# A change to a kernel

A Trainium2 kernel in Tile for eight cores. Each change is traced through the code before it is run; then its result is given, and at the end why.

## The inputs

From the reference program:

~~~python
kernel_name = 'mk_seq_preln_d1_jaxref_r4_85541d'
_drawn_inputs = setup_float32
def setup_float32(seed: int=0):
    np.random.seed(seed)
    _w = jnp.asarray
    def _L0_attn_setup():
        import jax, jax.numpy as jnp
        import numpy as np
        B, T, D, H = (64, 128, 256, 256)
        key = jax.random.key(0)
        k1, k2, k3 = jax.random.split(key, 3)
        scale = 0.02
        return {'x': jax.random.normal(k1, (B, T, D), dtype=jnp.float32), 'Wi': jax.random.normal(k2, (H, D), dtype=jnp.float32) * scale, 'bi': jnp.zeros((H,), dtype=jnp.float32), 'Wh': jax.random.normal(k3, (H, H), dtype=jnp.float32) * scale, 'bh': jnp.zeros((H,), dtype=jnp.float32)}
    _L0_attn_in = _L0_attn_setup()
    def _L0_ffn_setup():
        import jax, jax.numpy as jnp
        import numpy as np
        B, T, D = (4, 512, 256)
        H, DH, E, SEL = (8, 64, 5, 2)
        def _topk_mask(logits, k):
            _, idx = jax.lax.top_k(logits, k)
            return jnp.sum(jax.nn.one_hot(idx, logits.shape[-1], dtype=logits.dtype), axis=-2)
        key = jax.random.key(0)
        ks = jax.random.split(key, 7)
        s = 0.02
        x = jax.random.normal(ks[0], (B, T, D), dtype=jnp.float32)
        Wq = jax.random.normal(ks[1], (D, H * DH), dtype=jnp.float32) * s
        Wk = jax.random.normal(ks[2], (D, H * DH), dtype=jnp.float32) * s
        Ws = jax.random.normal(ks[3], (D, H * E), dtype=jnp.float32) * s
        Wd = jax.random.normal(ks[4], (D, H * E), dtype=jnp.float32) * s
        Wv = jax.random.normal(ks[5], (E, D, DH), dtype=jnp.float32) * s
        Wo = jax.random.normal(ks[6], (E, DH, D), dtype=jnp.float32) * s
        return {'x': x, 'Wq': Wq, 'Wk': Wk, 'Ws': Ws, 'Wd': Wd, 'Wv': Wv, 'Wo': Wo}
    _L0_ffn_in = _L0_ffn_setup()
    _d = {'L0_attn_x': _L0_attn_in['x'], 'L0_attn_Wi': _L0_attn_in['Wi'], 'L0_attn_bi': _L0_attn_in['bi'], 'L0_attn_Wh': _L0_attn_in['Wh'], 'L0_attn_bh': _L0_attn_in['bh'], 'L0_ffn_Wq': _L0_ffn_in['Wq'], 'L0_ffn_Wk': _L0_ffn_in['Wk'], 'L0_ffn_Ws': _L0_ffn_in['Ws'], 'L0_ffn_Wd': _L0_ffn_in['Wd'], 'L0_ffn_Wv': _L0_ffn_in['Wv'], 'L0_ffn_Wo': _L0_ffn_in['Wo']}
    _x0 = _d['L0_attn_x']
    _d['L0_attn_x'] = jax.random.normal(jax.random.fold_in(jax.random.key(0), 1), (2, 2048, 256), dtype=_x0.dtype)
    del _x0
    return _d
def setup_float32(seed=0):
    import zlib
    import numpy as np
    out = dict(_drawn_inputs(seed))
    spreads = {'L0_attn_bi': (0.0, 0.1), 'L0_attn_bh': (0.0, 0.1)}
    factors = {'L0_ffn_Wq': 8.0,
     'L0_ffn_Wk': 8.0,
     'L0_ffn_Ws': 7.448,
     'L0_ffn_Wd': 5.795,
     'L0_ffn_Wv': 2.752,
     'L0_ffn_Wo': 2.773}
    for name, (base, spread) in spreads.items():
        noise = np.random.default_rng([zlib.crc32(name.encode()), seed]).standard_normal(out[name].shape)
        drawn = base * np.exp(spread * noise) if base else spread * noise
        out[name] = jnp.asarray(drawn.astype(out[name].dtype))
    for name, factor in factors.items():
        out[name] = (out[name] * factor).astype(out[name].dtype)
    return out
def setup_inputs():
    return {k: jnp.asarray(v).astype(jnp.bfloat16) for k, v in setup_float32(0).items()}
~~~

## The kernel

This version passes the check below. Parts that the changes do not touch are left out, as marked.

~~~python
import ml_dtypes
import numpy as np
import concourse.bass as bass
from concourse import mybir
ACT = mybir.ActivationFunctionType
OP = mybir.AluOpType
AX = mybir.AxisListType
ET = mybir.EngineType
F32 = mybir.dt.float32
I32 = mybir.dt.int32
BF = mybir.dt.bfloat16
NH = 8
ROUNDS = 8
NBF = 5
COLS = ((0, 136), (136, 264), (264, 392), (392, 520))
ALL8 = [list(range(8))]
PV_EARLY = {12: 4, 15: 4}
PV_AT = 17
PV_RATE, PV_LATE = 4, 4.4
V0_AT, V1_AT = 25, 38
H_TOL = 2e-3
SUM_LO, SUM_HI = 1e-25, 1e30
QK_MAX = 5120.0
RING = 12
def input_shard_spec():
    return {}
def exact_path(tc, ins, out):
    nc = tc.nc
    V, S, G, P = nc.vector, nc.scalar, nc.gpsimd, nc.tensor
# ... lines 30 to 33 left out
    of = out[:, :, :].rearrange("b t d -> (b t) d")
    x2_d = nc.dram_tensor("fb_x2", [4096, 256], F32)
# ... lines 36 to 38 left out
    ):
        identf = k.tile([128, 128], F32, name="f_identf")
        identb = k.tile([128, 128], BF, name="f_identb")
        nc.sync.dma_start(out=identf[:], in_=identf_d[:, :])
        nc.sync.dma_start(out=identb[:], in_=identb_d[:, :])
        eps = k.tile([128, 1], F32, name="f_eps")
        V.memset(eps[:], 1e-5)
        H = k.tile([128, 2, 2, 2048], F32, name="f_h")
        QT = k.tile([128, 4, 4096], BF, name="f_q")
        KT = k.tile([128, 4, 4096], BF, name="f_k")
        VV = k.tile([128, 32, 8, 64], BF, name="f_v")
        MO = k.tile([128, 32, 40], F32, name="f_mo")
        wq = k.tile([128, 2, 1024], BF, name="f_wq")
        nc.sync.dma_start(out=wq[:, :, 0:512], in_=ins["L0_ffn_Wq"][:, :].rearrange("(a p) d -> p a d", p=128))
        nc.sync.dma_start(out=wq[:, :, 512:1024], in_=ins["L0_ffn_Wk"][:, :].rearrange("(a p) d -> p a d", p=128))
        wvb = k.tile([128, 2, 320], BF, name="f_wv")
# ... lines 55 to 57 left out
        wgb = t.tile([128, 2, 80], BF, name="f_wgb")
        wg = k.tile([128, 2, 80], F32, name="f_wg")
# ... lines 60 to 62 left out
        wo = k.tile([128, 3, 256], BF, name="f_wo")
# ... lines 64 to 66 left out
        wT = k.tile([128, 2, 2, 256], F32, name="f_wT")
        bias = k.tile([128, 2], F32, name="f_bias")
        bb = t.tile([128, 2, 2], BF, name="f_bb")
# ... lines 70 to 73 left out
        def layer_norm(dst, src):
            st = t.tile([128, 6], F32, name="f_st")
            mv = t.tile([128, 2], F32, name="f_mv")
            V.bn_stats(st[:], src)
            V.bn_aggr(mv[:], st[:])
            rs = t.tile([128, 1], F32, name="f_rs")
            S.activation(rs[:], mv[:, 1:2], ACT.Sqrt, bias=eps[:, 0:1])
            V.reciprocal(rs[:], rs[:])
            V.tensor_scalar(dst, src, mv[:, 0:1], rs[:, 0:1], OP.subtract, OP.mult)
        with tc.psum_pool(name="fp", bufs=1) as ps:
            for i, n in enumerate(("L0_attn_Wi", "L0_attn_Wh")):
                wb = t.tile([128, 2, 256], BF, name="f_wb")
                nc.sync.dma_start(out=wb[:], in_=ins[n][:, :].rearrange("(a p) d -> p a d", p=128))
                m = ps.tile([128, 2, 256], BF, name="f_m")
# ... lines 88 to 91 left out
            with tc.For_i(0, 16, 1) as n:
                for b in range(2):
                    xt = t.tile([128, 256], BF, name="f_xt")
                    xv = ins["L0_attn_x"][b, :, :].rearrange("(n p) d -> n p d", p=128)
                    nc.sync.dma_start(out=xt[:], in_=xv[bass.ds(n, 1), :, :].squeeze(0))
                    xn = t.tile([128, 256], F32, name="f_xn")
                    layer_norm(xn[:], xt[:])
                    tr = ps.tile([128, 2, 128], F32, name="f_tr")
                    for a in range(2):
                        P.transpose(tr[:, a, :], xn[:, a * 128:(a + 1) * 128], identf[:])
                    xT = t.tile([128, 2, 128], F32, name="f_xT")
                    V.tensor_copy(xT[:], tr[:])
                    xi = ps.tile([128, 2, 128], F32, name="f_xi")
# ... lines 105 to 111 left out
            hc = k.tile([128, 2, 2], F32, name="f_hc")
            hz = k.tile([128, 2, 2], F32, name="f_hz")
            V.memset(hc[:], 0.0)
            with tc.For_i(0, 256, 1) as i:
                xin = t.tile([128, 2, 2, 8], F32, name="f_xin")
                V.tensor_copy(xin[:], H[:, :, :, bass.ds(i * 8, 8)])
                for u in range(8):
                    r = ps.tile([128, 2, 2], F32, name="f_r")
# ... lines 120 to 127 left out
            with tc.For_i(0, 16, 1) as n:
                for b in range(2):
                    xt = t.tile([128, 256], BF, name="f_xt")
                    xv = ins["L0_attn_x"][b, :, :].rearrange("(n p) d -> n p d", p=128)
                    nc.sync.dma_start(out=xt[:], in_=xv[bass.ds(n, 1), :, :].squeeze(0))
                    hs = t.tile([128, 2, 128], F32, name="f_hs")
                    V.tensor_copy(hs[:], H[:, :, b, bass.ds(n * 128, 128)])
                    tr = ps.tile([128, 2, 128], F32, name="f_tr")
                    for a in range(2):
                        P.transpose(tr[:, a, :], hs[:, a, :], identf[:])
                    x2 = t.tile([128, 256], F32, name="f_x2")
# ... lines 139 to 141 left out
                    xn = t.tile([128, 256], F32, name="f_xn")
                    layer_norm(xn[:], x2[:])
                    tr2 = ps.tile([128, 2, 128], F32, name="f_tr")
                    for a in range(2):
                        P.transpose(tr2[:, a, :], xn[:, a * 128:(a + 1) * 128], identf[:])
                    xT = t.tile([128, 2, 128], F32, name="f_xT")
                    V.tensor_copy(xT[:], tr2[:])
                    xTb = t.tile([128, 2, 128], BF, name="f_xTb")
                    V.tensor_copy(xTb[:], tr2[:])
                    for p in range(4):
                        for which, dst in ((0, QT), (1, KT)):
                            m = ps.tile([128, 128], F32, name="f_xi")
# ... lines 154 to 157 left out
                    lg = ps.tile([128, 80], F32, name="f_m")
                    for a in range(2):
                        P.matmul(lg[:], xT[:, a, :], wg[:, a, :], start=a == 0, stop=a == 1)
                    gl = t.tile([128, 16, 5], F32, name="f_gl")
                    V.tensor_copy(gl[:].rearrange("p g e -> p (g e)"), lg[:])
                    cmp = t.tile([128, 16, 5, 5], F32, name="f_cmp")
# ... lines 164 to 171 left out
                    mk = t.tile([128, 16, 5], F32, name="f_mk")
# ... lines 173 to 176 left out
                    sg = t.tile([128, 8, 5], F32, name="f_sg")
# ... lines 178 to 180 left out
                    xvp = ps.tile([128, 320], F32, name="f_r")
                    for a in range(2):
                        P.matmul(xvp[:], xTb[:, a, :], wvb[:, a, :], start=a == 0, stop=a == 1)
                    xvs = t.tile([128, 5, 64], F32, name="f_xvs")
                    V.tensor_copy(xvs[:].rearrange("p e k -> p (e k)"), xvp[:])
                    pr = t.tile([128, 8, 64], F32, name="f_pr")
                    va = t.tile([128, 8, 64], F32, name="f_va")
# ... lines 188 to 195 left out
        ):
            with tc.For_i(0, 16, 1) as n:
                for b in range(2):
                    qs = t.tile([128, 4, 128], BF, name="f_qs")
                    V.tensor_copy(qs[:], QT[:, :, bass.ds(n * 128 + b * 2048, 128)])
                    ms = t.tile([128, 40], F32, name="f_ms")
                    V.tensor_copy(ms[:], MO[:, bass.ds(n + b * 16, 1), :].squeeze(1))
                    x2 = t.tile([128, 256], F32, name="f_x2")
                    x2v = x2_d[b * 2048:(b + 1) * 2048, :].rearrange("(n p) d -> n p d", p=128)
                    nc.sync.dma_start(out=x2[:], in_=x2v[bass.ds(n, 1), :, :].squeeze(0))
                    gs = t.tile([128, 5, 64], F32, name="f_gs")
                    for h in range(8):
                        p, o = h // 2, (h % 2) * 64
                        sc = psc.tile([128, 2048], F32, name="f_sc")
# ... lines 210 to 213 left out
                        nm = t.tile([128, 1], F32, name="f_nm")
                        V.tensor_reduce(nm[:], sc[:], AX.X, OP.max)
                        V.tensor_scalar(nm[:], nm[:], -0.125, None, OP.mult)
                        pb = t.tile([128, 2048], BF, name="f_pb")
                        rs = t.tile([128, 1], F32, name="f_rs2")
                        S.activation(pb[:], sc[:], ACT.Exp, bias=nm[:, 0:1], scale=0.125, accum_out=rs[:])
                        pt = psc.tile([128, 16, 128], BF, name="f_pt")
                        for c in range(16):
                            P.transpose(pt[:, c, :], pb[:, c * 128:(c + 1) * 128], identb[:])
                        pT = t.tile([128, 16, 128], BF, name="f_pT")
                        V.tensor_copy(pT[:], pt[:])
                        ac = psc.tile([128, 64], F32, name="f_ac")
# ... lines 226 to 228 left out
                        at = t.tile([128, 64], F32, name="f_at")
                        V.tensor_scalar(at[:], ac[:], rs[:, 0:1], None, OP.mult)
                        tt = t.tile([128, 5, 64], F32, name="f_tt")
                        V.tensor_tensor((tt if h else gs)[:], at[:].unsqueeze(1).to_broadcast([128, 5, 64]),
                                        ms[:, h * 5:h * 5 + 5].unsqueeze(2).to_broadcast([128, 5, 64]), OP.mult)
                        if h:
                            V.tensor_tensor(gs[:], gs[:], tt[:], OP.add)
                    gb = t.tile([128, 320], BF, name="f_gb")
                    V.tensor_copy(gb[:], gs[:].rearrange("p e k -> p (e k)"))
                    gp = psc.tile([128, 3, 128], BF, name="f_ac2")
                    gT = t.tile([128, 3, 128], BF, name="f_gT")
# ... lines 240 to 243 left out
                    op = psc.tile([128, 256], F32, name="f_ac")
# ... lines 245 to 247 left out
                    ob = t.tile([128, 256], BF, name="f_ob")
# ... lines 249 to 251 left out
def kernel(tc, ins, outs):
    nc = tc.nc
    x, out = ins["L0_attn_x"], outs[0]
    V, S, G, P = nc.vector, nc.scalar, nc.gpsimd, nc.tensor
# ... lines 256 to 263 left out
    ):
# ... lines 265 to 272 left out
        def misctile(shape, dt=F32):
            return miscp.tile(shape, dt, name="misc", tag="misc")
        def acctile(shape):
            return accp.tile(shape, F32, name="acc", tag="acc")
        def etile(bank, shape, dt=F32):
            if bank == "X":
                return acctile(shape)
            if bank == "M":
                return misctile(shape, dt)
            return eps[bank].tile(shape, dt, name=f"e{bank}", tag="e")
        pid = nc.sync.partition_id()
        xf = x[:, :, :].rearrange("b t d -> (b t) d")
        xo = w.tile([128, 4, 256], BF, name="xo")
        xhalo = ew.tile([NH, 256], BF, name="xhalo")
        hf = ew.tile([NH, 1], BF, name="hf")
# ... lines 288 to 293 left out
        fl2 = ew.tile([128, 520], BF, name="fl2")
        G.memset(fl2[:], 0.0)
        b2 = ew.tile([128, 256], BF, name="b2")
        G.memset(b2[:], 0.0)
        nc.sync.dma_start(out=fl2[0:2, :], in_=flag_d[bass.ds(pid, 1), :].to_broadcast([2, 520]))
        wqk = ew.tile([128, 2, 1024], BF, name="wqk")
        wvg = ew.tile([128, 2, 400], BF, name="wvg")
        identb = w.tile([128, 128], BF, name="identb")
        wi = ew.tile([128, 2, 256], BF, name="wi")
        wh = ew.tile([128, 2, 256], BF, name="wh")
        S.dma_start(out=identb[:], in_=identb_d[:, :])
        S.dma_start(out=wi[:], in_=ins["L0_attn_Wi"][:, :].rearrange("(a p) d -> p a d", p=128))
        S.dma_start(out=wh[:], in_=ins["L0_attn_Wh"][:, :].rearrange("(a p) d -> p a d", p=128))
        G.dma_start(out=b2[0:1, :], in_=ins["L0_attn_bi"][:].unsqueeze(0))
        G.dma_start(out=b2[1:2, :], in_=ins["L0_attn_bh"][:].unsqueeze(0))
        S.dma_start(out=wqk[:, :, 0:512], in_=ins["L0_ffn_Wq"][:, :].rearrange("(a p) d -> p a d", p=128))
        S.dma_start(out=wqk[:, :, 512:1024], in_=ins["L0_ffn_Wk"][:, :].rearrange("(a p) d -> p a d", p=128))
# ... lines 311 to 317 left out
        wo = w.tile([128, 3, 256], BF, name="wo")
# ... lines 319 to 321 left out
        mean1 = w.tile([128, 1], BF, name="mean1")
        V.memset(mean1[:], 1.0 / 256.0)
        onesf = ew.tile([128, 128], F32, name="onesf")
        V.memset(onesf[:], 1.0)
        ones1 = w.tile([128, 1], BF, name="ones1")
        V.memset(ones1[:], 1.0)
        D = [ew.tile([128, 2, 521], BF, name=f"D{i}") for i in range(2)]
        for d in D:
            V.memset(d[:, :, 0:1], 0.0)
        vown = [w.tile([128, 4, 4, 65], BF, name=f"vown{i}") for i in range(2)]
        for v in vown:
            G.memset(v[:, :, :, 64:65], 1.0)
        mv = ew.tile([128, 5, 2], F32, name="mv")
        V.memset(mv[:, 4, :], 1.0)
        epsc = w.tile([128, 1], F32, name="epsc")
        V.memset(epsc[:], 1e-5)
        xf8 = ew.tile([128, 1], F32, name="xf8")
        S.activation(xf8[:], epsc[:], ACT.Sqrt)
        identf = w.tile([128, 128], F32, name="identf")
        V.tensor_copy(identf[:], identb[:])
        cenb = ew.tile([128, 2, 256], BF, name="cenb")
# ... lines 343 to 345 left out
        wiT = ew.tile([128, 2, 256], BF, name="wiT")
        whT = ew.tile([128, 2, 256], BF, name="whT")
        for bank, src, dst in ((2, wi, wiT), (3, wh, whT)):
            m = etile(bank, [128, 2, 256], BF)
            for a in range(2):
                for b in range(2):
                    P.transpose(m[:, b, a * 128:(a + 1) * 128], src[:, a, b * 128:(b + 1) * 128], identb[:])
            S.copy(dst[:], m[:])
        wqkc = w.tile([128, 2, 1024], BF, name="wqkc")
        wvc = w.tile([128, 2, 320], BF, name="wvc")
        wgc = w.tile([128, 2, 80], F32, name="wgc")
        def center_mm(m, a, part, lo, hi_):
            src = wqk if part < 2 else wvg
            o = part * 512 if part < 2 else 0
            for b in range(2):
                P.matmul(m[:, lo:hi_], cenb[:, b, a * 128:(a + 1) * 128], src[:, b, o + lo:o + hi_],
                         start=b == 0, stop=b == 1)
        def center_ev(m, a, part):
            if part == 2:
                S.copy(wvc[:, a, :], m[:, 0:320])
                S.copy(wgc[:, a, :], m[:, 320:400])
            else:
                S.copy(wqkc[:, a, part * 512:part * 512 + 512], m[:])
        xT = w.tile([128, 2, 512], BF, name="xT")
        xtm = etile("M", [128, 2, 512], BF)
        for q in range(4):
            for dk in range(2):
                P.transpose(xtm[:, dk, q * 128:(q + 1) * 128], xo[:, q, dk * 128:(dk + 1) * 128], identb[:])
        S.copy(xT[:], xtm[:])
        cms = [etile(b, [128, 512]) for b in (0, 1, 3)]
        center_mm(cms[0], 0, 0, 0, 512)
        center_mm(cms[1], 1, 0, 0, 512)
        center_mm(cms[2], 0, 1, 0, 512)
        st = ew.tile([128, 5, 6], F32, name="st")
# ... lines 380 to 385 left out
        rs1 = ew.tile([128, 5], F32, name="rs1")
# ... lines 387 to 392 left out
        xn = ew.tile([128, 4, 256], F32, name="xn")
        xnh = ew.tile([NH, 256], F32, name="xnh")
        xhi = ew.tile([128, 2, 520], BF, name="xhi")
        xlo = ew.tile([128, 2, 520], BF, name="xlo")
        trs = [etile(b, [128, 2, 136]) for b in (4, 5, "M", "X")]
        V.tensor_scalar(xnh[:], xhalo[:], mv[0:NH, 4, 0:1], rs1[0:NH, 4:5], OP.subtract, OP.mult)
        def xhat_a(g):
            c0, c1 = COLS[g]
            V.tensor_scalar(xn[:, g, :], xo[:, g, :], mv[:, g, 0:1], rs1[:, g:g + 1], OP.subtract, OP.mult)
            tr = trs[g]
            for dk in range(2):
                o = 0
                if g == 0:
                    o = NH
                    P.transpose(tr[:, dk, 0:NH], xnh[:, dk * 128:(dk + 1) * 128], identf[0:NH, 0:NH])
                P.transpose(tr[:, dk, o:o + 128], xn[:, g, dk * 128:(dk + 1) * 128], identf[:])
            S.copy(xhi[:, :, c0:c1], tr[:, :, 0:c1 - c0])
        def xhat_b(g):
            c0, c1 = COLS[g]
            tr = trs[g]
            V.tensor_tensor(xlo[:, :, c0:c1], tr[:, :, 0:c1 - c0], xhi[:, :, c0:c1], OP.subtract)
        R = []
        def fill(g):
# ... lines 416 to 419 left out
            for i, xx in enumerate((xhi, xlo)):
                for mm in range(2):
                    ms = slice(mm * 128, (mm + 1) * 128)
                    if i == 0:
                        P.matmul(r[:, mm, 0:n], b2[:, ms], fl2[:, c0:c1], start=mm == 0, stop=False,
                                 skip_group_check=True)
                    for dk in range(2):
                        P.matmul(r[:, mm, 0:n], wiT[:, dk, ms], xx[:, dk, c0:c1], start=False,
                                 stop=i == 1 and dk == 1, skip_group_check=True)
        hb = [ew.tile([128, 2, 520], BF, name=f"hb{i}") for i in range(2)]
        hf32 = [ew.tile([128, 2, 520], F32, name=f"hf{i}") for i in range(2)]
        def hof(k):
            return hb[k % 2] if k <= NBF else hf32[k % 2]
# ... lines 433 to 445 left out
        def mm_step(k, g):
            c0, c1 = COLS[g]
            n = c1 - c0
            d = D[k % 2]
            for mm in range(2):
                for j in range(2):
                    P.matmul(R[g][:, mm, 0:n], whT[:, j, mm * 128:(mm + 1) * 128], d[:, j, c0:c1],
                             start=False, stop=j == 1, skip_group_check=True)
        xhat_a(0)
        xhat_a(1)
# ... lines 456 to 474 left out
        wsq = ew.tile([128, 2, 512], F32, name="wsq")
        nsq = ew.tile([128, 2, 2], F32, name="nsq")
        for i in range(2):
            G.tensor_tensor(wsq[:], wqk[:, :, i * 512:(i + 1) * 512], wqk[:, :, i * 512:(i + 1) * 512], OP.mult)
            f = 256
            while f >= 1:
                dst = wsq[:, :, 0:f] if f > 1 else nsq[:, i, :].unsqueeze(2)
                G.tensor_tensor(dst, wsq[:, :, 0:f], wsq[:, :, f:2 * f], OP.add)
                f //= 2
        x2b = w.tile([128, 2, 512], BF, name="x2b")
        x2f = w.tile([128, 2, 512], F32, name="x2f")
        sq = ew.tile([128, 2, 512], BF, name="sq")
        qT = w.tile([128, 4, 512], BF, name="qT")
        kown = w.tile([128, 4, 512], BF, name="kown")
        rbc = w.tile([128, 512], F32, name="rbc")
        xvb = w.tile([128, 4, 320], BF, name="xvb")
        pieces = []
        for bank, a, part in ((4, 1, 1), (5, 0, 2), (4, 1, 2)):
            n = 512 if part < 2 else 400
            pieces += [(bank, a, part, 0, n // 2, None), (bank, a, part, n // 2, n, True)]
        evq = []
        cm = [None]
        nr = ew.tile([128, 4], F32, name="nr")
        okw = w.tile([128, 1], F32, name="okw")
        nrm = [None]
        def norm0():
            nrm[0] = etile(5, [128, 4])
            P.matmul(nrm[0][:], onesf[:], nsq[:].rearrange("p a b -> p (a b)"), start=True, stop=True)
        norm_ops = [
            norm0,
# ... lines 505 to 510 left out
        for k in range(2, ROUNDS):
            for g in range(4):
# ... lines 513 to 518 left out
                if pieces and g in (0, 2):
                    bank, a, part, lo, hi_, fin = pieces.pop(0)
                    if lo == 0:
                        cm[0] = etile(bank, [128, 512])
                    center_mm(cm[0], a, part, lo, hi_)
                    if fin:
                        evq.append((cm[0], a, part))
        q0, k0, stt = etile(4, [128, 512]), etile(5, [128, 512]), etile("M", [128, 4, 2])
        xvs = []
        lg = acctile([128, 4, 80])
        def logits(q):
            for dk in range(2):
                P.matmul(lg[:, q, :], x2f[:, dk, q * 128:(q + 1) * 128], wgc[:, dk, :],
                         start=dk == 0, stop=dk == 1)
        for g in range(4):
# ... lines 534 to 542 left out
            for dk in range(2):
                P.matmul(stt[:, g, 0:1], x2b[:, dk, c], mean1[:], start=g == 0 and dk == 0,
                         stop=dk == 1, skip_group_check=True)
        def xv_mm(g):
            xv = etile(g, [128, 320])
            xvs.append(xv)
            for dk in range(2):
                P.matmul(xv[:], x2b[:, dk, g * 128:g * 128 + 128], wvc[:, dk, :], start=dk == 0, stop=dk == 1)
# ... lines 551 to 554 left out
        for g in range(4):
            for dk in range(2):
                P.matmul(stt[:, g, 1:2], sq[:, dk, g * 128:g * 128 + 128], mean1[:], start=False,
                         stop=dk == 1, skip_group_check=True)
        hdif = w.tile([128, 2, 512], F32, name="hdif")
        G.tensor_tensor(hdif[:], hof(ROUNDS)[:, :, NH:], hof(ROUNDS - 1)[:, :, NH:], OP.subtract)
# ... lines 561 to 565 left out
        v2 = ew.tile([128, 4], F32, name="v2")
        S.activation(v2[:], stt[:, :, 0], ACT.Square)
        S.copy(xvb[:, 0, :], xvs[0][:])
        V.scalar_tensor_tensor(v2[:], stt[:, :, 1], 1e-5, v2[:], OP.add, OP.subtract)
        V.tensor_scalar(v2[:], v2[:], 1e-5, None, OP.max)
        rst = w.tile([128, 4], F32, name="rst")
        S.activation(rst[:], v2[:], ACT.Sqrt)
        V.reciprocal(rst[:], rst[:])
        S.copy(xvb[:, 1, :], xvs[1][:])
        S.activation(xf8[:], epsc[:], ACT.Exp)
        diag = ew.tile([128, 4, 128], F32, name="diag")
        for h2 in range(2):
            V.tensor_tensor(diag[:, h2 * 2:h2 * 2 + 2, :], identf[:].unsqueeze(1).to_broadcast([128, 2, 128]),
                            rst[:, h2 * 2:h2 * 2 + 2].unsqueeze(2).to_broadcast([128, 2, 128]), OP.mult)
        gl = [w.tile([128, 32, 5], F32, name=f"gl{i}") for i in range(2)]
        gls = w.tile([128, 4, 40], F32, name="gls")
        cmp = w.tile([128, 4, 32, 5], BF, name="cmp")
        c2 = w.tile([128, 2, 32, 5], BF, name="c2")
        rank = [w.tile([128, 32, 5], BF, name=f"rank{i}") for i in range(2)]
        rsth = w.tile([128, 4], F32, name="rsth")
        th = w.tile([128, 4, 40], F32, name="th")
        wv = w.tile([128, 4, 8, 5], BF, name="wv")
        mo_mask = w.tile([128, 4, 40], BF, name="mo_mask")
        def rank_ops(i):
            g_ = gl[i]
            def op(e, lo, hi_, cop):
                n = hi_ - lo
                dst = cmp[:, lo:hi_, :, e].rearrange("p a g -> p g a")
                src = g_[:, :, lo:hi_] if cop == OP.is_ge else g_[:, :, lo + 1:hi_ + 1]
                return lambda: V.tensor_tensor(dst, src, g_[:, :, e:e + 1].to_broadcast([128, 32, n]), cop)
            ops = [op(e, 0, e, OP.is_ge) for e in range(1, 5)] + [op(e, e, 4, OP.is_gt) for e in range(4)]
            ops.append(lambda: V.tensor_tensor(c2[:], cmp[:, 0:2], cmp[:, 2:4], OP.add))
            ops.append(lambda: V.tensor_tensor(rank[i][:], c2[:, 0], c2[:, 1], OP.add))
            return ops
        def gl_view(i):
            return gl[i][:].rearrange("p (q g) e -> p q (g e)", q=4)
        def gates_v():
            S.activation(th[:], gls[:], ACT.Tanh, scale=0.5)
            for f in r0:
                f()
            V.scalar_tensor_tensor(th[:], th[:], 1.0, rsth[:].unsqueeze(2).to_broadcast([128, 4, 40]),
                                   OP.add, OP.mult)
            V.scalar_tensor_tensor(wv[:].rearrange("p q h e -> p q (h e)"),
                                   rank[0][:].rearrange("p (q g) e -> p q (g e)", q=4), 2.0, th[:],
                                   OP.is_lt, OP.mult)
        def gates_o():
            for f in rank_ops(1):
                f()
            V.tensor_scalar(mo_mask[:], rank[1][:].rearrange("p (q g) e -> p q (g e)", q=4), 2.0, None, OP.is_lt)
        def qk_mm(dst, which, p):
            for dk in range(2):
                P.matmul(dst, wqkc[:, dk, which * 512 + p * 128:which * 512 + p * 128 + 128], x2b[:, dk, :],
                         start=dk == 0, stop=dk == 1)
        for h2 in range(2):
            c = slice(h2 * 256, h2 * 256 + 256)
            bc = etile(h2, [128, 256])
            P.matmul(bc[:], onesf[:], diag[:, h2 * 2:h2 * 2 + 2, :].rearrange("p a b -> p (a b)"),
                     start=True, stop=True)
            S.copy(rbc[:, c], bc[:])
        logits(2)
        logits(3)
        S.copy(xvb[:, 2, :], xvs[2][:])
        V.tensor_copy(xvb[:, 3, :], xvs[3][:])
        for h2 in range(2):
# ... lines 630 to 632 left out
        V.tensor_copy(gl_view(0), lg[:, :, 0:40])
        G.tensor_tensor(gls[:], gl_view(0), rst[:].unsqueeze(2).to_broadcast([128, 4, 40]), OP.mult)
        G.tensor_scalar(rsth[:], rst[:], 0.5, None, OP.mult)
        r0 = rank_ops(0)
        for _ in range(5):
            r0.pop(0)()
        def qk_ev(p, which, t):
            V.tensor_tensor((qT if which == 0 else kown)[:, p, :], t, rbc[:], OP.mult)
# ... lines 641 to 646 left out
        def bank(i):
            return scps[1].tile([128, 512], F32, name=f"s1{i}", tag=f"s1{i}")[:]
        def sctile():
            i = (0, 2)[nsc[0] % 2]
            nsc[0] += 1
            return scps[i].tile([128, 2, 512], F32, name=f"sc{i}", tag="sc")
# ... lines 653 to 658 left out
        dr_cm = tc.tile_pool(name="dr", bufs=1, space=bass.MemoryType.DRAM)
        dr = dr_cm.__enter__()
        kall = [dr.tile([8, 128, n], BF, name=f"kall{i}") for i, n in enumerate((1024, 512, 512))]
        vall = [dr.tile([8, 128, 1040], BF, name=f"vall{i}") for i in range(2)]
        oall = [w.tile([128, 8, n], BF, name=f"oall{i}") for i, n in enumerate((512, 256, 258))]
        krem = [[w.tile([128, n, 512], BF, name=f"krem{i}_{j}") for j in range(3)] for i, n in enumerate((2, 1, 1))]
        vrem = [[w.tile([128, 4, 4, 65], BF, name=f"vrem{i}_{j}") for j in range(3)] for i in range(2)]
        ofin = [w.tile([128, 2, 256], BF, name=f"ofin{i}") for i in range(2)]
        olast = w.tile([128, 258], BF, name="olast")
        G.memset(olast[:, 256:258], 1.0)
        with tc.collective(replica_groups=ALL8, sems=8,
                           shared_outs=[t[:] for t in kall + vall + oall]) as cc:
            def gather(i, dst, src):
                inc = cc.remote_dma_broadcast_einops(
                    dst[:], src, remote_sem=cc.sems[i], repeat="R p f -> S R p f" if i < 4 or i == 7 else "R p f -> S p R f")
                cc.wait_inc(cc.sems[i], inc, acquire=[dst[:]])
            gpid = nc.gpsimd.partition_id()
            def fetch(dst, src, shape, js=(0, 1, 2), eng=nc.sync):
                me = pid if eng is nc.sync else gpid
                for j in js:
                    slot = (me + (j + 1)) % 4 + (me // 4) * 4
                    eng.dma_start(out=dst[j][:].rearrange(shape), in_=src[bass.ds(slot, 1), :, :].squeeze(0))
# ... lines 681 to 685 left out
            def qk(p, ps, j, half):
                kt_ = kown[:, p, :] if j == 0 else (krem[0][j - 1][:, p, :] if p < 2 else krem[p - 1][j - 1][:, 0, :])
                t = sctile()
                if half in ("a", "b"):
                    q0_ = ps * 256 + (128 if half == "b" else 0)
                    for kt in range(4):
                        for hh in range(2):
                            b = hh * 64
                            P.matmul(t[:, hh, kt * 128:(kt + 1) * 128], kt_[b:b + 64, kt * 128:(kt + 1) * 128],
                                     qT[b:b + 64, p, q0_:q0_ + 128], start=True, stop=True)
                for k2 in range(2 if half in (0, 1) else 0):
                    kt = half * 2 + k2
                    for hh in range(2):
                        b = hh * 64
                        P.matmul(t[:, hh, k2 * 256:(k2 + 1) * 256], kt_[b:b + 64, kt * 128:(kt + 1) * 128],
                                 qT[b:b + 64, p, ps * 256:(ps + 1) * 256], start=True, stop=True)
                pt = (opool if j == 0 else ppool).tile([128, 2, 512], BF, name="po" if j == 0 else "pt")
                S.activation(pt[:], t[:], ACT.Exp, scale=0.125)
                prob[(p, ps, j, half)] = pt
            wvx = {}
            def gv_expand(hh, q):
                t = t2.tile([128, 4, 5, 64], BF, name="wvx", bufs=6)
                G.tensor_copy(t[:], wv[:, q, hh * 4:hh * 4 + 4, :].unsqueeze(3).to_broadcast([128, 4, 5, 64]))
                wvx[(hh, q)] = t
            def gv_mul(hh, q, direct=False):
                pr = t2.tile([128, 4, 5, 64], BF, name="pr", bufs=4)
                xb = xvb[:, q, :].rearrange("p (e k) -> p e k", e=5).unsqueeze(1).to_broadcast([128, 4, 5, 64])
                wb = wv[:, q, hh * 4:hh * 4 + 4, :].unsqueeze(3).to_broadcast([128, 4, 5, 64])
                V.tensor_tensor(pr[:], xb, wb if direct else wvx[(hh, q)][:], OP.mult)
                wvx[(hh, q, "p")] = pr
            vps = {}
            def gv_sum(hh, q):
                if hh not in vps:
                    vps[hh] = (bank(0), bank(1)) if hh else (misctile([128, 512])[:], acctile([128, 512])[:])
                pr = wvx[(hh, q, "p")]
                o = vps[hh][q // 2][:, (q % 2) * 256:(q % 2) * 256 + 256]
                first = (q // 2, hh) not in vps
                vps[(q // 2, hh)] = True
                for e in range(5):
                    P.matmul(o.rearrange("p (h k) -> p h k", h=4), identb[:], pr[:, :, e, :],
                             start=first and e == 0, stop=e == 4, skip_group_check=True)
            def gv_ev(hh, u, eng):
                dst = vown[hh][:, u * 2:u * 2 + 2, :, 0:64]
                src = vps[hh][u].rearrange("p (q h k) -> p q h k", q=2, h=4)
                (S.copy if eng is S else V.tensor_copy)(dst, src)
            Gs = [w.tile([128, 2, 320], F32, name=f"G{i}") for i in range(2)]
            oacc = {}
            npair = [0]
            accs = {}
            def pair(n):
                k = npair[0]
                npair[0] += 1
                if k < 3 or k % 2 == 0:
                    return acctile([128, n, 65])[:], misctile([128, n, 65])[:]
                return tuple(bank(r)[:, 0:n * 65].rearrange("p (n k) -> p n k", k=65) for r in range(2))
            def idle_pair():
                if npair[0] % 2:
                    return bank(0), bank(1)
                return acctile([128, 512])[:], misctile([128, 512])[:]
            def pv(p, ps, j, half, hh):
                pt = prob[(p, ps, j, half)]
# ... lines 747 to 750 left out
                if first and end:
                    accs[0] = (bank(1)[:, 0:130].rearrange("p (n k) -> p n k", k=65),)
                    P.matmul(accs[0][0], identf[:], oacc[(3, 1)][:].rearrange("p (h q) k -> p h q k", h=2)[:, :, 1],
                             start=True, stop=False, skip_group_check=True)
                elif first and tail and p == 3:
                    accs[0] = tuple(bank(r)[:, 0:130].rearrange("p (n k) -> p n k", k=65) for r in range(2))
                elif first and tail:
                    accs[0] = acctile([128, 2, 65])[:], misctile([128, 2, 65])[:]
                elif first:
                    accs[0] = pair(4)
# ... lines 761 to 767 left out
                for n, (o, lhs, kt) in enumerate(parts):
                    if end:
                        P.matmul(accs[0][0][:, o, :], lhs, vt[:, kt, h % 4, :], start=False, stop=last and n == 3,
                                 skip_group_check=True)
                        continue
                    for r in range(2):
                        rows = slice(r * 64, r * 64 + 64)
                        P.matmul(accs[0][r][:, o, :], lhs[rows], vt[rows, kt, h % 4, :], start=first and n == 0,
                                 stop=last and n >= len(parts) - 2, skip_group_check=True)
                if hh == 1:
                    prob.pop((p, ps, j, half))
                if last:
                    if j == 0:
                        t = w.tile([128, 4, 65], F32, name=f"oacc{p}{ps}")
# ... lines 782 to 788 left out
            sched = []
            tails = {}
            def combine(p, ps):
                at = t2.tile([128, 4, 65], F32, name="at")
                V.tensor_tensor(at[:], accs[0][0], oacc[(p, ps)][:], OP.add)
                V.tensor_tensor(at[:], accs[0][1], at[:], OP.add)
                rc = t2.tile([128, 2, 2, 1], F32, name="rc")
                rcv = rc[:].rearrange("p a b c -> p (a b) c")
                V.reciprocal(rcv, at[:, :, 64:65])
                mo = t2.tile([128, 2, 2, 5], F32, name="mo")
                mk = mo_mask[:, ps * 2:ps * 2 + 2, p * 10:p * 10 + 10].rearrange("p q (h e) -> p h q e", h=2)
                V.tensor_tensor(mo[:], mk, rc[:].to_broadcast([128, 2, 2, 5]), OP.mult)
                keep = p + ps > 2
                T = t2.tile([128, 4, 5, 64], BF, name="T", tag="Tk" if keep else "T", bufs=1)
                Tv = T[:].rearrange("p (h q) e k -> p h (q e k)", h=2)
                gv = Gs[ps][:].rearrange("p q f -> p (q f)")
                if p < 3:
                    V.tensor_tensor(T[:], at[:, :, 0:64].unsqueeze(2).to_broadcast([128, 4, 5, 64]),
                                    mo[:].rearrange("p h q e -> p (h q) e").unsqueeze(3).to_broadcast([128, 4, 5, 64]),
                                    OP.mult)
                    if p == 0:
                        G.tensor_tensor(gv, Tv[:, 0], Tv[:, 1], OP.add)
                    else:
                        G.tensor_tensor(gv, gv, Tv[:, 0], OP.add)
                        d = gbs[ps][:].rearrange("p q f -> p (q f)") if p + ps == 2 else gv
                        G.tensor_tensor(d, gv, Tv[:, 1], OP.add)
                    V.tensor_copy(rsum[:, p * 2 + ps, :].unsqueeze(2), at[:, :, 64:65])
                    return
                V.tensor_tensor(T[:], at[:, :, 0:64].unsqueeze(2).to_broadcast([128, 4, 5, 64]),
                                mo[:].rearrange("p h q e -> p (h q) e").unsqueeze(3).to_broadcast([128, 4, 5, 64]),
                                OP.mult)
                V.tensor_copy(rsum[:, p * 2 + ps, :].unsqueeze(2), at[:, :, 64:65])
                V.tensor_tensor(Tv[:, 0], Tv[:, 0], Tv[:, 1], OP.add)
                sched.append(T)
            def combine_tail(p, qt):
                at = accs[0][0]
                if (p, qt) != (3, 1):
                    at = t2.tile([128, 2, 65], F32, name="att")
                    V.tensor_tensor(at[:], accs[0][0],
                                    oacc[(p, 1)][:].rearrange("p (h q) k -> p h q k", h=2)[:, :, qt], OP.add)
                    V.tensor_tensor(at[:], accs[0][1], at[:], OP.add)
                rc = t2.tile([128, 2, 1], F32, name="rct")
                V.reciprocal(rc[:], at[:, :, 64:65])
                mo = t2.tile([128, 2, 5], F32, name="mot")
                V.tensor_tensor(mo[:], mo_mask[:, 2 + qt, p * 10:p * 10 + 10].rearrange("p (h e) -> p h e", h=2),
                                rc[:].to_broadcast([128, 2, 5]), OP.mult)
                if (p, qt) == (3, 1):
                    T = [t2.tile([128, 5, 64], BF, name="Th", bufs=2) for _ in range(2)]
                    for hh in range(2):
                        V.tensor_tensor(T[hh][:], at[:, hh, 0:64].unsqueeze(1).to_broadcast([128, 5, 64]),
                                        mo[:, hh, :].unsqueeze(2).to_broadcast([128, 5, 64]), OP.mult)
                else:
                    T = t2.tile([128, 2, 5, 64], BF, name="Tt", bufs=3)
                    V.tensor_tensor(T[:], at[:, :, 0:64].unsqueeze(2).to_broadcast([128, 2, 5, 64]),
                                    mo[:].unsqueeze(3).to_broadcast([128, 2, 5, 64]), OP.mult)
                if (p, qt) == (2, 1):
                    tails["at"] = at
                elif qt == 0:
                    V.tensor_copy(rsum[:, p * 2 + 1, qt * 2:qt * 2 + 2].unsqueeze(2), at[:, :, 64:65])
                else:
                    V.tensor_scalar(okb[:].unsqueeze(2), at[:, :, 64:65], SUM_LO, None, OP.is_ge)
                    V.scalar_tensor_tensor(okb[:].unsqueeze(2), at[:, :, 64:65], SUM_HI, okb[:].unsqueeze(2),
                                           OP.is_le, OP.mult)
                    V.tensor_copy(rsum[:, 5, 2:4].unsqueeze(2), tails["at"][:, :, 64:65])
                    sum_check()
                tails[(p, qt)] = T
                if (p, qt) == (2, 0):
                    Tv = T[:].rearrange("p h e k -> p h (e k)")
                    V.tensor_tensor(Tv[:, 0], Tv[:, 0], Tv[:, 1], OP.add)
            gT0a = w.tile([128, 512], BF, name="gT0a")
            gT0b = w.tile([64, 256], BF, name="gT0b")
            gTa = [[w.tile([128, 2, 128], BF, name=f"gTa{i}{q}") for q in range(2 * i)] for i in range(2)]
            gTb = [[w.tile([64, 128], BF, name=f"gTb{i}{q}") for q in range(2 * i)] for i in range(2)]
            gbs = [w.tile([128, 2, 320], BF, name=f"gb{i}") for i in range(2)]
            of = out[:, :, :].rearrange("b t d -> (b t) d").rearrange("(r s q p) d -> s p r q d", r=8, s=2, q=2, p=128)
            mg = {}
            def t_sum(ms, srcs, first, last, alone=True):
                for c in (0, 1, 2):
                    n = 128 if c < 2 else 64
                    o = ms[0][:, c * 128:c * 128 + 128] if c < 2 else ms[1][0:64, 0:128]
                    for i, src in enumerate(srcs):
                        P.matmul(o, src[:, c * 128:c * 128 + n], identb[:], start=first and i == 0 and (c == 0 or c == 2 and alone),
                                 stop=last and i == len(srcs) - 1, skip_group_check=True)
            def t_rows(T, qt=None):
                return [T[:, hh if qt is None else hh * 2 + qt].rearrange("p e k -> p (e k)") for hh in range(2)]
            def stage_g(qt):
                mg[qt] = (bank(0), bank(1)) if qt == 0 else (misctile([128, 512])[:], acctile([128, 512])[:])
                t_sum(mg[qt], [gbs[1][:, qt, :]] + t_rows(tails[(2, qt)])[0:1 + qt], True, False)
            def stage_a(qt):
                if qt == 0:
                    t_sum(mg[qt], t_rows(tails[(3, 0)]), False, True)
                for hh in range(2 * qt):
                    t_sum(mg[qt], [tails[(3, qt)][hh][:].rearrange("p e k -> p (e k)")], False, hh == 1)
            def stage_c(ps, qt, m):
                (V.tensor_copy if ps == 0 else S.copy)(gTa[ps][qt][:].rearrange("p a b -> p (a b)"), m[0][:, 0:256])
                V.tensor_copy(gTb[ps][qt][:], m[1][0:64, 0:128])
            def stage_a0(qt):
                if qt == 0:
                    mg["0"] = acctile([128, 512])[:], misctile([128, 512])[:]
                m = mg["0"][qt]
                t_sum((m, m[:, 256:]), [gbs[0][:, qt, :], t_rows(sched[0], qt)[0]], True, True, False)
                V.tensor_copy(gT0a[:, qt * 256:qt * 256 + 256], m[:, 0:256])
                V.tensor_copy(gT0b[:, qt * 128:qt * 128 + 128], m[0:64, 256:384])
            def stage_b(ps, qt, o):
                for c in range(3):
                    if ps == 0:
                        lhs = gT0a[:, qt * 256 + c * 128:][:, 0:128] if c < 2 else gT0b[:, qt * 128:qt * 128 + 128]
                    else:
                        lhs = gTa[ps][qt][:, c, :] if c < 2 else gTb[ps][qt][:]
                    P.matmul(o, lhs, wo[0:128 if c < 2 else 64, c, :], start=c == 0, stop=c == 2)
                dst = olast[:, 0:256] if ps == 1 and qt == 1 else ofin[ps][:, qt, :]
                V.tensor_tensor(dst, o, xrow[:, ps * 2 + qt, :], OP.add)
                if ps == 1:
                    gather(5 + qt, oall[1 + qt], ofin[1][:, 0, :] if qt == 0 else olast[:])
                    if qt == 1:
                        S.copy(junk2[:], olast[0:1, 0:1])
                        nc.scalar.dma_start(out=of[1, :, :, 0, :], in_=oall[1][:, :, 0:256])
                        nc.sync.dma_start(out=of[1, :, :, 1, :], in_=oall[2][:, :, 0:256])
                elif qt == 1:
                    gather(4, oall[0], ofin[0][:].rearrange("p a b -> p (a b)"))
                    for q_ in range(2):
                        nc.sync.dma_start(out=of[0, :, :, q_, :],
                                          in_=oall[0][:].rearrange("p r (q d) -> p r q d", q=2)[:, :, q_, :])
            xrow = w.tile([128, 4, 256], F32, name="xrow")
            rsum = w.tile([128, 8, 4], F32, name="rsum")
            hmax = w.tile([128, 1], F32, name="hmax")
            okr = w.tile([128, 8, 4], F32, name="okr")
            G.memset(rsum[:, 7, 2:4], 1.0)
            okp = w.tile([128, 1], F32, name="okp")
            okb = w.tile([128, 2], F32, name="okb")
            okr2 = w.tile([128, 8, 4], F32, name="okr2")
            def state_check():
                V.tensor_reduce(hmax[:], hdif[:].rearrange("p a b -> p (a b)"), AX.X, OP.max, apply_absolute_value=True)
                V.scalar_tensor_tensor(okw[:], hmax[:], H_TOL, okw[:], OP.is_le, OP.mult)
            def sum_check():
                G.tensor_scalar(okr[:], rsum[:], SUM_LO, None, OP.is_ge)
                G.tensor_scalar(okr2[:], rsum[:], SUM_HI, None, OP.is_le)
                G.tensor_tensor(okr[:], okr[:], okr2[:], OP.mult)
                G.tensor_tensor(okr[:], okr[:], okw[:].unsqueeze(2).to_broadcast([128, 8, 4]), OP.mult)
            def x_rows(h2):
                m = idle_pair()[0].rearrange("p (a b) -> p a b", a=2)
                for q in range(2):
                    for dk in range(2):
                        c = (h2 * 2 + q) * 128
                        P.transpose(m[:, q, dk * 128:(dk + 1) * 128], x2f[:, dk, c:c + 128], identf[:])
                V.tensor_copy(xrow[:, h2 * 2:h2 * 2 + 2, :], m[:])
            def kq_mm(p):
                t = bank(0), bank(1)
                for which in (1, 0):
                    qk_mm(t[which], which, p)
                return t
            kqt = {}
            junk = w.tile([1, 1], BF, name="junk")
            junk2 = w.tile([1, 1], BF, name="junk2")
            def after(t):
                G.tensor_copy(junk[:], t)
            def side(i):
                if i == 0:
                    gates_v()
                elif i == 1:
                    S.copy(gl_view(1), lg[:, :, 40:80])
                    kqt[1] = kq_mm(1)
                    qk_ev(1, 1, kqt[1][1])
# ... lines 952 to 957 left out
                elif i == 2:
                    kqt[2] = (acctile([128, 512]), misctile([128, 512]))
                    for which in (1, 0):
                        qk_mm(kqt[2][which][:], which, 2)
# ... lines 962 to 965 left out
                elif i == 4:
                    gather(2, kall[1], kown[:, 2, :])
                    fetch(krem[0], kall[0], "p a b -> p (a b)", (2,), G)
                    fetch(krem[1], kall[1], "p a b -> p (a b)")
                    kqt[3] = bank(0), bank(1)
                    qk_mm(kqt[3][1], 1, 3)
                    qk_ev(3, 1, kqt[3][1])
# ... lines 973 to 994 left out
                    if i == 14:
                        gv_ev(1, 0, V)
                    if i == 16:
                        gv_ev(1, 1, V)
                elif i == 24:
                    gates_o()
                elif i == 17:
                    after(vrem[0][0][0:1, 0, 0, 0:1])
                    gather(3, vall[1], vown[1][:].rearrange("p a b c -> p (a b c)"))
                    gather(7, kall[2], kown[:, 3, :])
                    fetch(vrem[1], vall[1], "p a b c -> p (a b c)")
                    fetch(krem[2], kall[2], "p a b -> p (a b)")
            def tail_c():
                stage_a(0)
                stage_c(1, 0, mg[0])
            def tail_b():
                stage_b(1, 0, bank(0)[:, 0:256])
            t0 = 32 + 12 * len(chunks)
            extra = {49: (x_rows, 0, 8), 61: (x_rows, 1, 8), 73: (state_check, None, 0), 98: (stage_a0, 0, 4),
                     99: (stage_a0, 1, 4), 100: (stage_b, 0, 2.5), 101: (stage_b, 1, 2.5),
                     t0 + 14: (stage_g, 0, 3), t0 + 16: (tail_c, None, 4), t0 + 18: (tail_b, None, 3)}
            work = []
            for k, t in enumerate(tiles):
                at = max(k + 2, 0 if t[2] == 0 else V0_AT if t[0] < 2 else V1_AT)
                for hh in range(2):
                    u = 2 * k + hh
                    work.append((at, 1, pv, t + (hh,)))
                    if u in extra:
                        fn, a, cost = extra[u]
                        if fn is stage_b:
                            fn = lambda q: stage_b(0, q, (misctile if q else acctile)([128, 256])[:])
                        work.append((0, cost, fn, () if a is None else (a,)))
            share = 0
            for i in range(len(tiles)):
                qk(*tiles[i])
                side(i)
                rate = PV_RATE if i < V1_AT else PV_LATE
                share = min(share + rate, 1.25 * rate) if i >= PV_AT else PV_EARLY.get(i, 0)
                while work and work[0][0] <= i and work[0][1] / 2 < share:
                    _, cost, fn, args = work.pop(0)
                    share -= cost
                    fn(*args)
            for _, _, fn, args in work:
                fn(*args)
            stage_g(1)
            stage_a(1)
            stage_c(1, 1, mg[1])
            V.tensor_reduce(okp[:], okr[:].rearrange("p a b -> p (a b)"), AX.X, OP.min)
            V.scalar_tensor_tensor(olast[:, 256:257], okb[:, 0:1], okb[:, 1:2], okp[:], OP.mult, OP.mult)
            stage_b(1, 1, bank(0)[:, 0:256])
            vote = misctile([1, 8])
            P.matmul(vote[:], ones1[:], oall[2][:, :, 256:257].rearrange("p r f -> p (r f)"), start=True, stop=True)
            vmin = w.tile([1, 1], F32, name="vmin")
            V.tensor_reduce(vmin[:], vote[:], AX.X, OP.min)
            bad = w.tile([1, 1], I32, name="bad")
            V.tensor_scalar(bad[:], vmin[:], 127.5, None, OP.is_lt)
            redo = nc.values_load(bad[0:1, 0:1], min_val=0, max_val=1)
# ... lines 1052 to 1062 left out
~~~

## The check

Each version is built for the chip and then run in the instruction-level simulator with its race detector on. The run must end, and the outputs must be finite and agree with the reference within bounds. A version can fail by a data race, a semaphore race, a deadlock, NaN or inf, wrong values, a read of memory that it has not written, or a refusal by the build. The simulator fills memory that was never written with NaN and refuses most reads of bytes that still belong to an earlier tile. Tile gives a tile its slot at its first write; tiles of one tag take their slots in the order in which the code first writes them, while other ready work may be reordered; a deadlock over slots is found when the kernel is built.

## Change 1, to the kernel above

~~~diff
--- before.py
+++ after.py
@@ -849,7 +849,7 @@
                     V.tensor_scalar(okb[:].unsqueeze(2), at[:, :, 64:65], SUM_LO, None, OP.is_ge)
                     V.scalar_tensor_tensor(okb[:].unsqueeze(2), at[:, :, 64:65], SUM_HI, okb[:].unsqueeze(2),
                                            OP.is_le, OP.mult)
-                    V.tensor_copy(rsum[:, 5, 2:4].unsqueeze(2), tails["at"][:, :, 64:65])
+                    S.copy(rsum[:, 5, 2:4].unsqueeze(2), tails["at"][:, :, 64:65])
                     sum_check()
                 tails[(p, qt)] = T
                 if (p, qt) == (2, 0):
@@ -872,8 +872,9 @@
             def t_rows(T, qt=None):
                 return [T[:, hh if qt is None else hh * 2 + qt].rearrange("p e k -> p (e k)") for hh in range(2)]
             def stage_g(qt):
-                mg[qt] = (bank(0), bank(1)) if qt == 0 else (misctile([128, 512])[:], acctile([128, 512])[:])
-                t_sum(mg[qt], [gbs[1][:, qt, :]] + t_rows(tails[(2, qt)])[0:1 + qt], True, False)
+                b0 = bank(0) if qt == 0 else None
+                mg[qt] = (b0, b0[:, 256:]) if qt == 0 else (misctile([128, 512])[:], acctile([128, 512])[:])
+                t_sum(mg[qt], [gbs[1][:, qt, :]] + t_rows(tails[(2, qt)])[0:1 + qt], True, False, qt == 1)
             def stage_a(qt):
                 if qt == 0:
                     t_sum(mg[qt], t_rows(tails[(3, 0)]), False, True)
@@ -881,7 +882,7 @@
                     t_sum(mg[qt], [tails[(3, qt)][hh][:].rearrange("p e k -> p (e k)")], False, hh == 1)
             def stage_c(ps, qt, m):
                 (V.tensor_copy if ps == 0 else S.copy)(gTa[ps][qt][:].rearrange("p a b -> p (a b)"), m[0][:, 0:256])
-                V.tensor_copy(gTb[ps][qt][:], m[1][0:64, 0:128])
+                (S.copy if qt == 0 else V.tensor_copy)(gTb[ps][qt][:], m[1][0:64, 0:128])
             def stage_a0(qt):
                 if qt == 0:
                     mg["0"] = acctile([128, 512])[:], misctile([128, 512])[:]
@@ -1004,15 +1005,10 @@
                     gather(7, kall[2], kown[:, 3, :])
                     fetch(vrem[1], vall[1], "p a b c -> p (a b c)")
                     fetch(krem[2], kall[2], "p a b -> p (a b)")
-            def tail_c():
-                stage_a(0)
-                stage_c(1, 0, mg[0])
-            def tail_b():
-                stage_b(1, 0, bank(0)[:, 0:256])
             t0 = 32 + 12 * len(chunks)
             extra = {49: (x_rows, 0, 8), 61: (x_rows, 1, 8), 73: (state_check, None, 0), 98: (stage_a0, 0, 4),
                      99: (stage_a0, 1, 4), 100: (stage_b, 0, 2.5), 101: (stage_b, 1, 2.5),
-                     t0 + 14: (stage_g, 0, 3), t0 + 16: (tail_c, None, 4), t0 + 18: (tail_b, None, 3)}
+                     t0 + 15: (stage_g, 0, 3), t0 + 17: (stage_a, 0, 3)}
             work = []
             for k, t in enumerate(tiles):
                 at = max(k + 2, 0 if t[2] == 0 else V0_AT if t[0] < 2 else V1_AT)
@@ -1036,6 +1032,8 @@
                     fn(*args)
             for _, _, fn, args in work:
                 fn(*args)
+            stage_c(1, 0, mg[0])
+            stage_b(1, 0, bank(0)[:, 0:256])
             stage_g(1)
             stage_a(1)
             stage_c(1, 1, mg[1])
~~~

### Trace

1. Hunks in diff order.
   - `combine_tail`: the copy of `tails["at"][:, :, 64:65]` into `rsum[:, 5, 2:4]` moves from `V` to `S`.
   - `stage_g`: for `qt == 0` one `bank(0)` tile replaces `bank(0), bank(1)`. The second region becomes `b0[:, 256:]`, and `t_sum` gets `alone = (qt == 1)`.
   - `stage_c`: the `gTb` copy runs on `S` when `qt == 0`, still on `V` when `qt == 1`.
   - `tail_c` and `tail_b` are removed. `extra` now holds `t0 + 15: stage_g(0)` and `t0 + 17: stage_a(0)`.
   - After the work list: `stage_c(1, 0, mg[0])` and `stage_b(1, 0, bank(0)[:, 0:256])` come before `stage_g(1)`.

2. The `rsum` copy. The source is the SBUF tile `att` (F32, [128, 2, 1] view) and the destination is an SBUF F32 view [128, 2, 1]. ScalarE reads and writes SBUF, so the operands are legal. Who writes the source? `combine_tail(2, 1)` writes `at` on V with two adds and stores it in `tails["at"]`. In the (3,1) call `at` is the PSUM accumulator, so no later `att` is allocated to take the slot. The next reader is `sum_check`, with `G.tensor_scalar(okr[:], rsum[:], SUM_LO, ...)`. It is traced after the copy, and Tile emits the cross-engine wait on `rsum`. On S, the neighbours before it are the Exps from `qk`, which do not depend on `rsum`. Closed.

3. The layout in `stage_g(0)`. With `ms = (b0, b0[:, 256:])`, c=0 goes to columns 0:128, c=1 to 128:256, and c=2 to `ms[1][0:64, 0:128]`, which is b0 partitions 0–63, columns 256:384. The regions are disjoint and the last ends at 384 of 512 F32 columns. One bank holds it all.

4. Do the start flags still hold with one bank? The flag is `start=first and i == 0 and (c == 0 or c == 2 and alone)`.
   - `stage_g(0)`: `first=True, alone=False`. Only c=0, i=0 starts. Its output has M=128, so the clear covers the bank on all four quadrants.
   - c=0, i=1 (`t_rows(tails[(2, 0)])[0]`) adds onto columns 0:128, whose bits are now set.
   - c=1, i=0 finds columns 128:256 clear and overwrites; i=1 adds.
   - c=2, i=0 finds columns 256:384 of quadrants 0 and 1 clear and overwrites; i=1 adds.
   - `stage_a(0)`: `first=False`, so both rows of `tails[(3, 0)]` add in all three regions and nothing clears.

   Had `alone` stayed True, the c=2 start would have wiped the bits of quadrants 0 and 1 for c=0 and c=1. The new argument prevents that. The Trainium skill's PSUM page states the rule that only the first group in the bank × quadrant carries `first_mm`, with disjoint columns after it. These groups use disjoint columns.

5. Could a later region be issued before the clearing matmul? All three i=0 matmuls read `gbs[1][:, 0, :]` and `identb`, so they are ready together and the start one is earliest in code order. The matmul stream on TensorE then runs in order. All contractions use K=128, so different row tiles are not involved. Closed.

6. `stage_g(1)`: `misctile` and `acctile` are two banks and `alone=True`, so c=0 and c=2 each start in their own bank. This is unchanged.

7. Are `tails[(2, 0)]` and `tails[(3, 0)]` present when needed? The tile list is not printed. The removed `tail_c` ran `stage_a(0)` after u = t0+16, and the removed `stage_g(0)` ran after t0+14. Both new calls come one unit later, so whatever existed then exists now. Both calls have their arguments: `() if a is None else (a,)` gives `(0,)` because 0 is not None.

8. Does the later placement collide with bank users? A tail group spans three js and two hh, six units. With `accs[0]` shared, groups are contiguous. The removed `tail_c` needed (3,0) complete by t0+16, so in groups aligned at t0 it ended at t0+11 at the latest. Its `bank(r)` pair is read by V in `combine_tail` and is free. Units t0+12..17 then have to be (2,1), on `acctile`/`misctile`, because (3,1) reads `tails["at"]` and comes last. (3,1) spans t0+18..23 on `bank(1)` alone.

9. Live range of b0: from after t0+15, through `stage_a(0)` after t0+17, to the two S copies in `stage_c` after the work list. Which calls ask for tag `s10` inside that range? The end branch takes `accs[0] = (bank(1)[...],)`, and the (2,1) tail takes acc and misc. `x_rows` runs at 49 and 61, and `stage_b(0, q)` uses acc/misc at 100 and 101. None takes `bank(0)` inside that range. The left-out lines of `pv` and `side` are not guessed at. No slot cycle appears. `bank(1)` is now not taken by `stage_g(0)`, so the first `end` matmul has one wait fewer.

10. After the list: `stage_c(1, 0, mg[0])` reads b0 with S into `gTa[1][0]` (columns 0:256) and `gTb[1][0]` (b0[0:64, 256:384], [64,128]). ScalarE may read PSUM and write BF SBUF. Both readers are on one engine, so the two copies cannot collide with each other on this bank. All writes to b0 precede these copies, and Tile tracks them.

11. `stage_b(1, 0, bank(0)[:, 0:256])` takes tag `s10` again. Its first write waits on the release of b0, which depends on the two S copies. Those depend on `stage_g(0)` and `stage_a(0)`, both traced earlier. Its lhs operands are the same gTa/gTb the copies wrote, so PE waits on S, and S waits on nothing later on PE. No cycle. The result goes through `V.tensor_tensor` into `ofin[1][:, 0, :]` before `gather(5, ...)`.

12. Moved gather: `gather(5, oall[1], ofin[1][:, 0, :])` is now traced after the (3,1) combine and `sum_check`, but still before `gather(6)`. It uses its own `cc.sems[5]`, so the increments cannot be confused with another wait. Only that gather writes `oall[1]`, and it is read only after `stage_b(1, 1)` by the DMA to `of[1, :, :, 0, :]`. The order is the same on all cores.

13. Following slots: `stage_g(1)` takes misc and acc, last used by (2,1) and drained by `combine_tail(2, 1)`. `stage_b(1, 1, bank(0)...)` waits for V's add of `stage_b(1, 0)`. `vote` takes misc after `stage_c(1, 1)` read it. The `Tt` tag has three buffers for (2,0), (3,0) and (2,1), so holding `tails[(3, 0)]` until t0+17 forces no reuse.

14. Weighing. No fault was met. The riskiest access is the shared bank in `stage_g(0)`, where a second start would erase partial sums. It is closed by `alone = qt == 1` together with `c == 2 and alone` in `t_sum`. The held `bank(0)` is the next risk, and it is closed by the end branch asking only for `bank(1)`. The residual doubt is the unprinted tile list. The forecast is that this version passes.

Verdict before the run: it passes the check (chance of passing: 93 in 100).

### Result

The version passed the check.

## Why change 1 passed

A near version deadlocked:

~~~text
concourse.bass_interp.DeadlockException: Deadlock detected!
Tile s10_2518 (needed by I-2523, InstMatmult from kernel.py::870) is waiting for a slot of tag 's10' (without tag= or offset=, a tile's tag is its name) of pool 'sc1' (bufs=1); all of that tag's slots are held by s10_2517.
If the tiles on a line above must be live at the same time, raise bufs= for their tag or give some of them another tag.
Core 0, ins I-2524, InstMatmult from kernel.py::870 deadlocked waiting for instruction I-2523, InstMatmult from kernel.py::870 to start in instruction I-2524
[cut]
~~~

From that version to this one:

~~~diff
--- before.py
+++ after.py
@@ -873,5 +873,6 @@
                 return [T[:, hh if qt is None else hh * 2 + qt].rearrange("p e k -> p (e k)") for hh in range(2)]
             def stage_g(qt):
-                mg[qt] = (bank(0), bank(0)[:, 256:]) if qt == 0 else (misctile([128, 512])[:], acctile([128, 512])[:])
+                b0 = bank(0) if qt == 0 else None
+                mg[qt] = (b0, b0[:, 256:]) if qt == 0 else (misctile([128, 512])[:], acctile([128, 512])[:])
                 t_sum(mg[qt], [gbs[1][:, qt, :]] + t_rows(tails[(2, qt)])[0:1 + qt], True, False, qt == 1)
             def stage_a(qt):
~~~

In `stage_g(0)` both accumulators now share one tile: `b0 = bank(0) if qt == 0 else None`, then `(b0, b0[:, 256:])`. The near version wrote `(bank(0), bank(0)[:, 256:])`. Every `bank(0)` call runs `scps[1].tile(...)` with tag `s10`, so that line made two tiles, and the message gives pool 'sc1' bufs=1.

In the near run s10_2517 held the only slot while I-2523 needed s10_2518. I-2523 is likely the first c=2 matmul in `t_sum`. s10_2517 had not been released: its later accessors are `stage_a(0)` and `stage_c(1, 0, mg[0])`, which come after that matmul in the code. The message then has I-2524 waiting for I-2523 to start. The rule is in the message: tiles live together need separate slots or tags. Slicing `b0` needs only one slot.

Sharing the bank also needs one start. `alone` is false for `qt == 0`, so only c=0 with i=0 starts. The Trainium skill's PSUM page says `first_mm` clears the bits of the whole bank in the written quadrants, so a c=2 start would have cleared the c=0 and c=1 bits in quadrants 0 and 1. The three regions use disjoint columns 0:128, 128:256 and 256:384. No run of a version with a c=2 start is shown.

The trace in hindsight. Step 3 (one tile, 384 of 512 columns) and step 4 (one start) decided it, with step 9 on the slot. The trace noted in step 1 that one `bank(0)` tile replaces two banks, and steps 9 and 11 asked about later `bank(0)` calls, but it never asked what a second `bank(0)` call inside `stage_g(0)` would do against one buffer, which is what broke the near version.

Steps 7 to 9 rest on the unprinted tile list and on left-out lines of `pv` and `side`. The pass settles that no slot cycle arises there in this build. It also settles in simulation the start flags and the moved gather. It does not confirm the guessed unit ranges, and it settles nothing about the chip.

To carry over. When two accumulators are merged into one PSUM bank, check that the allocating helper is called once and its tile sliced, since each call asks for another slot of the tag. Check too that, where their groups are open at once in one bank × quadrant, only the first matmul there carries the start flag.
